# A change to a kernel

A Trainium2 kernel in Tile. Each change is traced through the code before it is run; then its result is given, and at the end why.

## The inputs

From the reference program:

~~~python
kernel_name = 'mk_seq_preln_d1_jaxref_r4_29c9e0'
_drawn_inputs = setup_inputs
def setup_inputs(seed: int=0):
    np.random.seed(seed)
    _w = jnp.asarray
    def _L0_attn_setup():
        import jax, jax.numpy as jnp
        import numpy as np
        NUM_HEADS = 16
        def _l2_normalize_complex(z):
            n = jnp.sqrt(jnp.sum(jnp.abs(z) ** 2, axis=-1, keepdims=True))
            return z / n
        key = jax.random.key(seed)
        k1, k2, k3, k4 = jax.random.split(key, 4)
        B, S, D = (4, 1024, 512)
        scale = 1.0 / np.sqrt(D)
        return {'x': jax.random.normal(k1, (B, S, D), dtype=jnp.float32), 'W_q': jax.random.normal(k2, (D, D), dtype=jnp.float32) * scale, 'W_kv': jax.random.normal(k3, (D, D), dtype=jnp.float32) * scale, 'W_o': jax.random.normal(k4, (D, D), dtype=jnp.float32) * scale}
    _L0_attn_in = _L0_attn_setup()
    def _L0_ffn_setup():
        import jax, jax.numpy as jnp
        import numpy as np
        B, S, H, I = (1, 64, 512, 1536)
        def _quantized_matmul(x, w, scale):
            wq = w.astype(jnp.float8_e4m3fn).astype(x.dtype)
            y = jnp.einsum('bsi,io->bso', x, wq)
            return y * scale
        key = jax.random.key(seed)
        ks = jax.random.split(key, 7)
        return {'x': jax.random.normal(ks[0], (B, S, H), dtype=jnp.float32), 'gate_w': jax.random.normal(ks[1], (H, I), dtype=jnp.float32) * 0.02, 'up_w': jax.random.normal(ks[2], (H, I), dtype=jnp.float32) * 0.02, 'down_w': jax.random.normal(ks[3], (I, H), dtype=jnp.float32) * 0.02, 'gate_scale': jax.random.uniform(ks[4], (I,), dtype=jnp.float32, minval=0.5, maxval=1.5), 'up_scale': jax.random.uniform(ks[5], (I,), dtype=jnp.float32, minval=0.5, maxval=1.5), 'down_scale': jax.random.uniform(ks[6], (H,), dtype=jnp.float32, minval=0.5, maxval=1.5)}
    _L0_ffn_in = _L0_ffn_setup()
    _d = {'L0_attn_x': _L0_attn_in['x'], 'L0_attn_W_q': _L0_attn_in['W_q'], 'L0_attn_W_kv': _L0_attn_in['W_kv'], 'L0_attn_W_o': _L0_attn_in['W_o'], 'L0_ffn_gate_w': _L0_ffn_in['gate_w'], 'L0_ffn_up_w': _L0_ffn_in['up_w'], 'L0_ffn_down_w': _L0_ffn_in['down_w'], 'L0_ffn_gate_scale': _L0_ffn_in['gate_scale'], 'L0_ffn_up_scale': _L0_ffn_in['up_scale'], 'L0_ffn_down_scale': _L0_ffn_in['down_scale']}
    _x0 = _d['L0_attn_x']
    _d['L0_attn_x'] = jax.random.normal(jax.random.fold_in(jax.random.key(seed), 1), (4, 512, 512), dtype=_x0.dtype)
    del _x0
    return _d
def setup_inputs(seed=0):
    import zlib
    import numpy as np
    out = dict(_drawn_inputs(seed))
    spreads = {}
    factors = {}
    for name, (base, spread) in spreads.items():
        noise = np.random.default_rng([zlib.crc32(name.encode()), seed]).standard_normal(out[name].shape)
        drawn = base * np.exp(spread * noise) if base else spread * noise
        out[name] = jnp.asarray(drawn.astype(out[name].dtype))
    for name, factor in factors.items():
        out[name] = (out[name] * factor).astype(out[name].dtype)
    return out
~~~

## The kernel

This version passes the check below.

~~~python
from contextlib import ExitStack
import concourse.bass as bass
import concourse.tile as tile
from concourse import mybir
from concourse._compat import with_exitstack
F32 = mybir.dt.float32
I32 = mybir.dt.int32
F32R = mybir.dt.float32r
AF = mybir.ActivationFunctionType
ALU = mybir.AluOpType
AX = mybir.AxisListType
PSUM = bass.MemoryType.PSUM
P = 128
HD = 32
HK = HD // 2
EPS = 1e-5
E4M3_MIN_NORMAL = 2.0**-6
E4M3_OVERFLOW = 464.0
ROUNDER = 1.5 * 2.0**20
DOWN = 2.0**-40
HUGE = 3.0e38
@with_exitstack
def tile_fft_attention_then_fp8_ffn(
    ctx: ExitStack,
    tc: tile.TileContext,
    x: bass.AP,
    w_q: bass.AP,
    w_kv: bass.AP,
    w_oT: bass.AP,
    gate_w: bass.AP,
    up_w: bass.AP,
    down_w: bass.AP,
    gate_scale: bass.AP,
    up_scale: bass.AP,
    down_scale: bass.AP,
    tables: bass.AP,
    out: bass.AP,
):
    nc = tc.nc
    B, S, D = x.shape
    FF = gate_w.shape[1]
    H = D // HD
    KC = D // P
    MC = FF // P
    TC = S // P
    NB = FF // S
    ctx.enter_context(tc.manual_schedule())
    const = ctx.enter_context(tc.tile_pool(name="const", bufs=1))
    big = ctx.enter_context(tc.tile_pool(name="big", bufs=6))
    work = ctx.enter_context(tc.tile_pool(name="work", bufs=2))
    ps = ctx.enter_context(tc.tile_pool(name="ps", bufs=2, space=PSUM))
    dram = ctx.enter_context(tc.tile_pool(name="dram", bufs=1, space=bass.MemoryType.DRAM))
    chunks = [(b, c) for b in range(B) for c in range(TC)]
    N = len(chunks)
    tab = const.tile([P, 5, P], F32, name="tab")
    nc.sync.dma_start(tab[:, :2, :], tables[:, :2, :])
    fwd, ident, inv, tri, ones = (tab[:, i, :] for i in range(5))
    xt = {}
    def load_x(i):
        b, c = chunks[i]
        t = work.tile([P, D], F32, tag="x", name=f"x_{b}_{c}", bufs=6)
        nc.sync.dma_start(t, x[b, c * P : (c + 1) * P, :])
        xt[i] = t
    def big_tile(name, dtype=F32):
        return big.tile([P, KC, D], dtype, tag="big", name=name)
    raw = []
    for i, w in enumerate((w_q, w_kv, w_oT)):
        t = big_tile(f"raw{i}")
        for j in range(KC):
            nc.sync.dma_start(t[:, j, :], w[j * P : (j + 1) * P, :])
            if (i, j) == (0, 1):
                load_x(0)
        raw.append(t)
        if i == 0:
            load_x(1)
        elif i == 1:
            nc.sync.dma_start(tab[:, 2:, :], tables[:, 2:, :])
            load_x(2)
    gus = const.tile([P, 2, MC], F32, name="gus")
    dsc = const.tile([P, D], F32, name="dsc")
    nc.scalar.dma_start(gus[:, 0, :], gate_scale)
    nc.scalar.dma_start(gus[:, 1, :], up_scale)
    nc.scalar.dma_start(dsc, down_scale.partition_broadcast(P))
    nhalf = const.tile([P, H], F32, name="nhalf")
    nc.gpsimd.memset(nhalf, -0.5)
    tri_r = const.tile([P, P], F32R, name="tri_r")
    ones_r = const.tile([P, P], F32R, name="ones_r")
    wg = const.tile([P, KC, FF], F32R, name="wg")
    wu = const.tile([P, KC, FF], F32R, name="wu")
    wd = const.tile([P, MC, D], F32R, name="wd")
    y_all = dram.tile([B, TC, P, D], F32, name="y_all")
    wq = big_tile("wq")
    wkv = big_tile("wkv")
    wo = big_tile("wo")
    def fold_in(w, r):
        pw = [ps.tile([P, D], F32, tag="acc", name=f"pw{i}", bufs=4) for i in range(KC)]
        for j in range(KC):
            for i in range(KC):
                nc.tensor.matmul(
                    pw[i][:, j * P : (j + 1) * P],
                    lhsT=r[:, j, i * P : (i + 1) * P],
                    rhs=fwd,
                    start=True,
                    stop=True,
                )
        for i in range(KC):
            (nc.scalar.copy, nc.vector.tensor_copy)[i % 2](w[:, i, :], pw[i])
    def fold_out(w, r):
        for j in range(KC):
            pw = ps.tile([P, D], F32, tag="acc", name="pw", bufs=4)
            nc.tensor.matmul(pw, lhsT=inv, rhs=r[:, j, :], start=True, stop=True)
            nc.scalar.copy(w[:, j, :], pw)
    QN = 1024
    QH = QN // D
    units = []
    for n in range(NB):
        for dst, src in ((wg, gate_w), (wu, up_w), (wd, down_w)):
            for k in range(0, KC, QH):
                if src is down_w:
                    to = dst[:, n * KC + k : n * KC + k + QH, :]
                else:
                    to = dst[:, k : k + QH, n * D : (n + 1) * D]
                units.append((to, src, n, k))
    staged = {}
    quant = {}
    def load_unit(u):
        _, src, n, k = units[u]
        if k == 0:
            t = big_tile("rawf")
            if src is down_w:
                rows = src[n * KC * P : (n + 1) * KC * P, :]
            else:
                rows = src[:, n * D : (n + 1) * D]
            nc.sync.dma_start(t, rows.rearrange("(k p) n -> p k n", p=P))
            staged[u] = staged[u + 1] = t
    def quant_abs(u):
        if u >= len(units):
            return
        k = units[u][3]
        w = staged[u][:, k : k + QH, :]
        a = work.tile([P, QH, D], F32, tag="qa", name=f"qa_{u}")
        nc.scalar.activation(a, w, AF.Abs, scale=DOWN)
        quant[u] = (w, a)
    def quant_step(u):
        if u not in quant:
            return
        w, a = quant[u]
        m = work.tile([P, QH, D], F32, tag="qm", name=f"qm_{u}", bufs=1)
        nc.vector.tensor_scalar(
            m.bitcast(I32), a.bitcast(I32), 0x7F800000, None, ALU.bitwise_and
        )
        nc.gpsimd.tensor_scalar(a, a, -E4M3_OVERFLOW * DOWN, HUGE, ALU.add, ALU.mult)
        quant[u] = (w, a, m)
    def quant_floor(u):
        if u in quant:
            _, a, m = quant[u]
            nc.vector.scalar_tensor_tensor(m, a, E4M3_MIN_NORMAL * DOWN, m, ALU.max, ALU.max)
    def quant_round(u):
        if u in quant:
            w, a, m = quant.pop(u)
            nc.vector.scalar_tensor_tensor(a, m, ROUNDER / DOWN, w, ALU.mult, ALU.add)
            nc.vector.scalar_tensor_tensor(
                units[u][0], m, -ROUNDER / DOWN, a, ALU.mult, ALU.add
            )
    def stats(src, name):
        st = work.tile([P, 6], F32, tag="st6", name=f"st_{name}", bufs=3)
        nc.vector.bn_stats(st, src)
        mv = work.tile([P, 2], F32, tag="mv", name=f"mv_{name}", bufs=5)
        nc.vector.bn_aggr(mv, st)
        rstd = work.tile([P, 1], F32, tag="rstd", name=f"rstd_{name}", bufs=5)
        nc.gpsimd.tensor_scalar(rstd, mv[:, 1:2], EPS, None, ALU.add)
        nc.gpsimd.tensor_tensor(rstd, rstd, nhalf[:, 0:1], ALU.pow)
        return mv, rstd
    def normed(src, mv_rstd, name):
        mv, rstd = mv_rstd
        xn = work.tile([P, D], F32, tag="xn", name=f"xn_{name}", bufs=3)
        nc.vector.tensor_scalar(xn, src, mv[:, 0:1], rstd, ALU.subtract, ALU.mult)
        return xn
    def transpose(src, name):
        pt = ps.tile([P, KC, P], F32, tag="tp", name=f"pt_{name}")
        for k in range(KC):
            nc.tensor.transpose(pt[:, k, :], src[:, k * P : (k + 1) * P], ident)
        return pt
    def heads(t):
        return t.rearrange("p (h f) -> p h f", f=HD)
    st_x, xns, xnTs, pqs, rns, qns, kns, sums, cums, qvs, qvTs, pos = ({} for _ in range(12))
    def nm(i):
        return "%d_%d" % chunks[i]
    def x_stats(i):
        st_x[i] = stats(xt[i], f"a{nm(i)}")
    def x_norm(i):
        xns[i] = normed(xt[i], st_x.pop(i), f"a{nm(i)}")
    def x_transpose(i):
        pt = transpose(xns.pop(i), f"a{nm(i)}")
        xnTs[i] = work.tile([P, KC, P], F32, tag="T", name=f"xnT_{nm(i)}", bufs=3)
        nc.scalar.copy(xnTs[i], pt)
    def spectrum(i, j):
        if j == 1:
            pqs[i] = {}
        pq = ps.tile([P, D], F32, tag="acc", name=f"pq{j}_{nm(i)}", bufs=4)
        w = (wq, wkv)[j]
        for k in range(KC):
            nc.tensor.matmul(
                pq, lhsT=xnTs[i][:, k, :], rhs=w[:, k, :], start=k == 0, stop=k == KC - 1
            )
        pqs[i][j] = pq
    def norms(i, j):
        sq = work.tile([P, D], F32, tag="tmp", name=f"sq{j}_{nm(i)}")
        nc.scalar.activation(sq, pqs[i][j], AF.Square)
        ss = work.tile([P, H], F32, tag=f"ss{j}", name=f"ss{j}_{nm(i)}")
        nc.vector.tensor_reduce(ss, heads(sq), AX.X, ALU.add)
        rns[i, j] = work.tile([P, H], F32, tag=f"rn{j}", name=f"rn{j}_{nm(i)}")
        nc.gpsimd.tensor_tensor(rns[i, j], ss, nhalf, ALU.pow)
    def scaled(i, j, t):
        nc.vector.tensor_tensor(
            heads(t),
            heads(pqs[i][j]),
            rns[i, j].unsqueeze(2).to_broadcast([P, H, HD]),
            ALU.mult,
        )
    def k_scaled(i):
        kn = work.tile([P, D], F32, tag="kn", name=f"kn_{nm(i)}", bufs=3)
        scaled(i, 1, kn)
        kh = work.tile([P, D], F32R, tag="kh", name=f"kh_{nm(i)}", bufs=3)
        kl = work.tile([P, D], F32R, tag="kl", name=f"kl_{nm(i)}", bufs=3)
        nc.scalar.copy(kh, kn)
        kns[i] = (kn, kh, kl)
    def k_low(i):
        kn, kh, kl = kns[i]
        nc.vector.tensor_tensor(kl, kn, kh.bitcast(F32), ALU.subtract)
    def q_scaled(i):
        qns[i] = work.tile([P, D], F32, tag="qn", name=f"qn_{nm(i)}")
        scaled(i, 0, qns[i])
    def k_sum(i):
        c = chunks[i][1]
        if c == 0:
            sums[i + 1] = kns[i]
        elif c + 1 < TC:
            s = work.tile([P, D], F32, tag="ksum", name=f"ksum_{nm(i)}")
            nc.gpsimd.tensor_tensor(s, sums[i][0], kns[i][0], ALU.add)
            sh = work.tile([P, D], F32R, tag="sh", name=f"sh_{nm(i)}")
            sl = work.tile([P, D], F32R, tag="sl", name=f"sl_{nm(i)}")
            nc.scalar.copy(sh, s)
            sums[i + 1] = (s, sh, sl)
    def k_sum_low(i):
        if 0 < chunks[i][1] < TC - 1:
            s, sh, sl = sums[i + 1]
            nc.vector.tensor_tensor(sl, s, sh.bitcast(F32), ALU.subtract)
    def running(i):
        cum = ps.tile([P, D], F32, tag="b", name=f"cum_{nm(i)}")
        parts = [(tri_r, v) for v in kns[i][1:]]
        if chunks[i][1] > 0:
            parts = [(ones_r, v) for v in sums[i][1:]] + parts
        for n, (w, v) in enumerate(parts):
            nc.tensor.matmul(cum, lhsT=w, rhs=v, start=n == 0, stop=n == len(parts) - 1)
        cums[i] = cum
    def products(i):
        qn, cum = qns.pop(i), cums.pop(i)
        qv = work.tile([P, D], F32, tag="qv", name=f"qv_{nm(i)}")
        cross = work.tile([P, D], F32, tag="cross", name=f"cross_{nm(i)}", bufs=1)
        qh, ch, xh = heads(qn), heads(cum), heads(cross)
        nc.vector.tensor_tensor(qv, qn, cum, ALU.mult)
        nc.vector.tensor_tensor(xh[:, :, :HK], qh[:, :, :HK], ch[:, :, HK:], ALU.mult)
        nc.vector.tensor_tensor(xh[:, :, HK:], qh[:, :, HK:], ch[:, :, :HK], ALU.mult)
        qvs[i] = (qv, cross)
    def combined(i):
        qv, cross = qvs[i]
        vh, xh = heads(qv), heads(cross)
        nc.gpsimd.tensor_tensor(
            vh[:, :, 1:HK], vh[:, :, 1:HK], vh[:, :, HK + 1 :], ALU.subtract
        )
        nc.gpsimd.tensor_tensor(
            vh[:, :, HK + 1 :], xh[:, :, 1:HK], xh[:, :, HK + 1 :], ALU.add
        )
    def v_transpose(i):
        pt = transpose(qvs.pop(i)[0], f"v{nm(i)}")
        qvTs[i] = work.tile([P, KC, P], F32, tag="T", name=f"qvT_{nm(i)}", bufs=3)
        nc.scalar.copy(qvTs[i], pt)
    def project(i):
        po = ps.tile([P, D], F32, tag="b", name=f"po_{nm(i)}")
        qvT = qvTs.pop(i)
        for k in range(KC):
            nc.tensor.matmul(
                po, lhsT=qvT[:, k, :], rhs=wo[:, k, :], start=k == 0, stop=k == KC - 1
            )
        pos[i] = po
    def finish(i):
        b, c = chunks[i]
        y = xt.pop(i)
        nc.vector.tensor_tensor(y, pos.pop(i), y, ALU.add)
        nc.sync.dma_start(y_all[b, c], y)
    ys, yhs, yls, st_y = {}, {}, {}, {}
    def load_y(b):
        ys[b] = big_tile(f"ys_{b}")
        nc.sync.dma_start(ys[b], y_all[b].rearrange("c p d -> p c d"))
    def y_stats(b, c):
        st_y[b, c] = stats(ys[b][:, c, :], f"f{b}_{c}")
    def y_norm(b, c):
        if c == 0:
            yhs[b] = big_tile(f"yh_{b}", F32R)
            yls[b] = big_tile(f"yl_{b}", F32R)
        xns["y", b, c] = normed(ys[b][:, c, :], st_y.pop((b, c)), f"f{b}_{c}")
    def y_transpose(b, c):
        pt = transpose(xns.pop(("y", b, c)), f"f{b}_{c}")
        s = slice(c * P, (c + 1) * P)
        hi, lo = yhs[b][:, :, s], yls[b][:, :, s]
        nc.scalar.copy(hi, pt)
        nc.vector.tensor_tensor(lo, pt, hi.bitcast(F32), ALU.subtract)
    def ffn(b, on_pe, behind):
        yh, yl = yhs.pop(b), yls.pop(b)
        y = ys.pop(b)
        fused = {}
        pd = []
        for m in range(MC + 1):
            if m < MC:
                pgu = []
                for j, w in enumerate((wg, wu)):
                    p = ps.tile([P, S], F32, tag="b", name=f"gu{j}_{b}_{m}")
                    for k in range(KC):
                        for v in (yh, yl):
                            nc.tensor.matmul(
                                p,
                                lhsT=w[:, k, m * P : (m + 1) * P],
                                rhs=v[:, k, :],
                                start=k == 0 and v is yh,
                                stop=k == KC - 1 and v is yl,
                            )
                    pgu.append(p)
                g = work.tile([P, S], F32, tag="tmp", name=f"g_{b}_{m}")
                nc.scalar.activation(g, pgu[0], AF.Silu, scale=gus[:, 0, m : m + 1])
                f = work.tile([P, S], F32, tag="qn", name=f"f_{b}_{m}")
                nc.vector.scalar_tensor_tensor(
                    f, pgu[1], gus[:, 1, m : m + 1], g, ALU.mult, ALU.mult
                )
                fh = work.tile([P, S], F32R, tag="kh", name=f"fh_{b}_{m}", bufs=3)
                fl = work.tile([P, S], F32R, tag="kl", name=f"fl_{b}_{m}", bufs=3)
                nc.scalar.copy(fh, f)
                nc.vector.tensor_tensor(fl, f, fh.bitcast(F32), ALU.subtract)
                fused[m] = (fh, fl)
                on_pe(m)
            if m > 0:
                for c in range(TC):
                    if m == 1:
                        pd.append(ps.tile([P, D], F32, tag="acc", name=f"pd_{b}_{c}", bufs=4))
                    for v in fused[m - 1]:
                        nc.tensor.matmul(
                            pd[c],
                            lhsT=v[:, c * P : (c + 1) * P],
                            rhs=wd[:, m - 1, :],
                            start=m == 1 and v is fused[m - 1][0],
                            stop=m == MC and v is fused[m - 1][1],
                        )
            if m < MC:
                behind(m)
        for c in range(TC):
            o = work.tile([P, D], F32, tag="x", name=f"o_{b}_{c}", bufs=6)
            nc.vector.tensor_tensor(o, pd[c], dsc, ALU.mult)
            nc.gpsimd.tensor_tensor(o, o, y[:, c, :], ALU.add)
            nc.sync.dma_start(out[b, c * P : (c + 1) * P, :], o)
    U1 = 12
    def at(f, i, *more):
        if 0 <= i < N:
            f(i, *more)
    x_stats(0)
    x_norm(0)
    fold_in(wq, raw[0])
    x_transpose(0)
    x_stats(1)
    x_norm(1)
    fold_in(wkv, raw[1])
    nc.vector.tensor_copy(tri_r, tri)
    nc.vector.tensor_copy(ones_r, ones)
    Y0 = N - TC
    for i in range(N):
        u = i - 1
        yc = 2 * (i - Y0)
        at(spectrum, i, 1)
        if i == 0:
            fold_out(wo, raw[2])
        if i < U1:
            load_unit(i)
        if i == Y0 - 2:
            load_y(0)
        at(finish, i - 3)
        at(load_x, i + 3)
        at(q_scaled, i - 1)
        at(k_scaled, i - 1)
        at(k_sum, i - 1)
        at(k_low, i - 1)
        if u < U1:
            quant_step(u)
        at(norms, i, 1)
        at(x_transpose, i + 1)
        at(v_transpose, i - 2)
        for c in range(max(yc, 0), min(yc + 2, TC)):
            y_stats(0, c)
        for c in range(max(yc - 4, 0), min(yc - 2, TC)):
            y_transpose(0, c)
        at(x_stats, i + 2)
        at(spectrum, i, 0)
        at(k_sum_low, i - 1)
        if u < U1:
            quant_floor(u)
            quant_round(u)
        if u + 1 < U1:
            quant_abs(u + 1)
        at(norms, i, 0)
        at(running, i - 1)
        at(x_norm, i + 2)
        for c in range(max(yc - 2, 0), min(yc, TC)):
            y_norm(0, c)
        at(products, i - 1)
        at(combined, i - 1)
        at(project, i - 2)
    for u in range(U1, len(units)):
        load_unit(u)
    finish(N - 3)
    q_scaled(N - 1)
    k_scaled(N - 1)
    k_low(N - 1)
    for b in range(B):
        def on_pe(m, b=b):
            if b == 0 and m == 0:
                v_transpose(N - 2)
                running(N - 1)
                products(N - 1)
                combined(N - 1)
                project(N - 2)
            if b == 0 and m == 1:
                finish(N - 2)
                v_transpose(N - 1)
            c = m - 8
            if b + 1 < B and 0 <= c < TC:
                y_transpose(b + 1, c)
        def behind(m, b=b):
            if b == 0:
                if m == 1:
                    project(N - 1)
                    finish(N - 1)
                u = U1 + m - 1
                if u - 1 >= U1:
                    quant_floor(u - 1)
                    quant_round(u - 1)
                if U1 <= u < len(units):
                    quant_abs(u)
                    quant_step(u)
            if b + 1 < B:
                if m == 4:
                    load_y(b + 1)
                if 0 <= m - 7 < TC:
                    y_norm(b + 1, m - 7)
                if 0 <= m - 6 < TC:
                    y_stats(b + 1, m - 6)
        ffn(b, on_pe, behind)
def _tables():
    import numpy as np
    n = np.arange(HD)[:, None]
    k = np.arange(1, HK)[None, :]
    a = 2.0 * np.pi * ((n * k) % HD) / HD
    one, alt = np.ones((HD, 1)), 1.0 - 2.0 * (n % 2)
    rt = 1.0 / np.sqrt(HD)
    fwd = np.concatenate([one * rt, np.cos(a) / 4, alt * rt, np.sin(a) / 4], axis=1)
    inv = np.concatenate([one, np.cos(a), alt, np.sin(a)], axis=1) / HD
    t = np.zeros((P, 5, P), np.float32)
    t[:, 0] = np.kron(np.eye(P // HD), fwd)
    t[:, 1] = np.eye(P)
    t[:, 2] = np.kron(np.eye(P // HD), inv)
    t[:, 3] = np.triu(np.ones((P, P)))
    t[:, 4] = 1.0
    return t
def kernel(**inputs):
    import numpy as np
    import concourse.bacc as bacc
    from concourse.bass_utils import run_bass_kernel_spmd
    def chunked(v):
        return np.ascontiguousarray(np.asarray(v).reshape(-1, P).T)
    given = {k: np.asarray(v) for k, v in inputs.items()}
    sent = {
        "x": given["L0_attn_x"],
        "w_q": given["L0_attn_W_q"],
        "w_kv": given["L0_attn_W_kv"],
        "w_oT": given["L0_attn_W_o"].T,
        "gate_w": given["L0_ffn_gate_w"],
        "up_w": given["L0_ffn_up_w"],
        "down_w": given["L0_ffn_down_w"],
        "gate_scale": chunked(given["L0_ffn_gate_scale"]),
        "up_scale": chunked(given["L0_ffn_up_scale"]),
        "down_scale": given["L0_ffn_down_scale"],
        "tables": _tables(),
    }
    nc = bacc.Bacc("TRN2", target_bir_lowering=False, num_devices=1)
    arrays, args = {}, []
    for name, a in sent.items():
        a = np.ascontiguousarray(a)
        arrays[f"in_{name}"] = a
        args.append(
            nc.dram_tensor(f"in_{name}", a.shape, mybir.dt.from_np(a.dtype), kind="ExternalInput").ap()
        )
    args.append(nc.dram_tensor("out_0", given["L0_attn_x"].shape, F32, kind="ExternalOutput").ap())
    with tile.TileContext(nc) as tc:
        tile_fft_attention_then_fp8_ffn(tc, *args)
    r = run_bass_kernel_spmd(nc, [arrays], core_ids=[0])
    return r.results[0]["out_0"]
~~~

## The check

Each version is built for the chip and then run in the instruction-level simulator with its race detector on. The run must end, and the outputs must be finite and agree with the reference within bounds. A version can fail by a data race, a semaphore race, a deadlock, NaN or inf, wrong values, a read of memory that it has not written, or a refusal by the build. The simulator fills memory that was never written with NaN and refuses most reads of bytes that still belong to an earlier tile. Tile gives a tile its slot at its first write; tiles of one tag take their slots in the order in which the code first writes them, while other ready work may be reordered; a deadlock over slots is found when the kernel is built.

## Change 1, to the kernel above

~~~diff
--- before.py
+++ after.py
@@ -155,13 +155,15 @@
         if u in quant:
             _, a, m = quant[u]
             nc.vector.scalar_tensor_tensor(m, a, E4M3_MIN_NORMAL * DOWN, m, ALU.max, ALU.max)
-    def quant_round(u):
+    def quant_round(u, part=None):
         if u in quant:
-            w, a, m = quant.pop(u)
-            nc.vector.scalar_tensor_tensor(a, m, ROUNDER / DOWN, w, ALU.mult, ALU.add)
-            nc.vector.scalar_tensor_tensor(
-                units[u][0], m, -ROUNDER / DOWN, a, ALU.mult, ALU.add
-            )
+            w, a, m = quant[u]
+            if part != 1:
+                nc.vector.scalar_tensor_tensor(a, m, ROUNDER / DOWN, w, ALU.mult, ALU.add)
+            if part != 0:
+                nc.vector.scalar_tensor_tensor(
+                    units[u][0], m, -ROUNDER / DOWN, a, ALU.mult, ALU.add
+                )
     def stats(src, name):
         st = work.tile([P, 6], F32, tag="st6", name=f"st_{name}", bufs=3)
         nc.vector.bn_stats(st, src)
@@ -183,7 +185,9 @@
         return pt
     def heads(t):
         return t.rearrange("p (h f) -> p h f", f=HD)
-    st_x, xns, xnTs, pqs, rns, qns, kns, sums, cums, qvs, qvTs, pos = ({} for _ in range(12))
+    st_x, xns, xnTs, pqs, sss, rns, qns, kns, sums, cums, qvs, qvTs, pos = (
+        {} for _ in range(13)
+    )
     def nm(i):
         return "%d_%d" % chunks[i]
     def x_stats(i):
@@ -204,13 +208,15 @@
                 pq, lhsT=xnTs[i][:, k, :], rhs=w[:, k, :], start=k == 0, stop=k == KC - 1
             )
         pqs[i][j] = pq
-    def norms(i, j):
+    def squares(i, j):
         sq = work.tile([P, D], F32, tag="tmp", name=f"sq{j}_{nm(i)}")
         nc.scalar.activation(sq, pqs[i][j], AF.Square)
         ss = work.tile([P, H], F32, tag=f"ss{j}", name=f"ss{j}_{nm(i)}")
         nc.vector.tensor_reduce(ss, heads(sq), AX.X, ALU.add)
+        sss[i, j] = ss
+    def norms(i, j):
         rns[i, j] = work.tile([P, H], F32, tag=f"rn{j}", name=f"rn{j}_{nm(i)}")
-        nc.gpsimd.tensor_tensor(rns[i, j], ss, nhalf, ALU.pow)
+        nc.gpsimd.tensor_tensor(rns[i, j], sss.pop((i, j)), nhalf, ALU.pow)
     def scaled(i, j, t):
         nc.vector.tensor_tensor(
             heads(t),
@@ -306,7 +312,7 @@
         hi, lo = yhs[b][:, :, s], yls[b][:, :, s]
         nc.scalar.copy(hi, pt)
         nc.vector.tensor_tensor(lo, pt, hi.bitcast(F32), ALU.subtract)
-    def ffn(b, on_pe, behind):
+    def ffn(b, on_pe, between, behind):
         yh, yl = yhs.pop(b), yls.pop(b)
         y = ys.pop(b)
         fused = {}
@@ -335,6 +341,7 @@
                 fh = work.tile([P, S], F32R, tag="kh", name=f"fh_{b}_{m}", bufs=3)
                 fl = work.tile([P, S], F32R, tag="kl", name=f"fl_{b}_{m}", bufs=3)
                 nc.scalar.copy(fh, f)
+                between(m)
                 nc.vector.tensor_tensor(fl, f, fh.bitcast(F32), ALU.subtract)
                 fused[m] = (fh, fl)
                 on_pe(m)
@@ -371,53 +378,73 @@
     nc.vector.tensor_copy(tri_r, tri)
     nc.vector.tensor_copy(ones_r, ones)
     Y0 = N - TC
+    turn = [0] + list(range(2, U1 + 1))
     for i in range(N):
-        u = i - 1
+        u = turn.index(i) if i in turn else None
         yc = 2 * (i - Y0)
         at(spectrum, i, 1)
         if i == 0:
+            load_unit(0)
             fold_out(wo, raw[2])
-        if i < U1:
-            load_unit(i)
+            squares(0, 1)
+            quant_abs(0)
         if i == Y0 - 2:
             load_y(0)
         at(finish, i - 3)
         at(load_x, i + 3)
-        at(q_scaled, i - 1)
         at(k_scaled, i - 1)
         at(k_sum, i - 1)
+        if u:
+            quant_step(u)
         at(k_low, i - 1)
-        if u < U1:
-            quant_step(u)
+        if i > 0:
+            squares(i, 1)
         at(norms, i, 1)
         at(x_transpose, i + 1)
         at(v_transpose, i - 2)
-        for c in range(max(yc, 0), min(yc + 2, TC)):
-            y_stats(0, c)
         for c in range(max(yc - 4, 0), min(yc - 2, TC)):
             y_transpose(0, c)
         at(x_stats, i + 2)
+        for c in range(max(yc, 0), min(yc + 2, TC)):
+            y_stats(0, c)
+        at(q_scaled, i - 1)
         at(spectrum, i, 0)
         at(k_sum_low, i - 1)
-        if u < U1:
+        if u:
             quant_floor(u)
             quant_round(u)
-        if u + 1 < U1:
-            quant_abs(u + 1)
-        at(norms, i, 0)
+        squares(i, 0)
         at(running, i - 1)
         at(x_norm, i + 2)
         for c in range(max(yc - 2, 0), min(yc, TC)):
             y_norm(0, c)
         at(products, i - 1)
         at(combined, i - 1)
+        norms(i, 0)
+        if u == 0:
+            quant_step(u)
+            quant_floor(u)
+            quant_round(u)
+        if i + 1 in turn:
+            u = turn.index(i + 1)
+            load_unit(u)
+            quant_abs(u)
         at(project, i - 2)
     for u in range(U1, len(units)):
         load_unit(u)
     finish(N - 3)
-    q_scaled(N - 1)
     k_scaled(N - 1)
     k_low(N - 1)
+    q_scaled(N - 1)
+    parts = []
+    for u in range(U1, len(units)):
+        parts += [(quant_step, u), (quant_floor, u), (quant_round, u, 0), (quant_round, u, 1)]
+    def next_part():
+        if parts:
+            f, *of = parts.pop(0)
+            if f is quant_step:
+                quant_abs(of[0])
+            f(*of)
     for b in range(B):
         def on_pe(m, b=b):
             if b == 0 and m == 0:
@@ -432,18 +459,16 @@
             c = m - 8
             if b + 1 < B and 0 <= c < TC:
                 y_transpose(b + 1, c)
+        def between(m, b=b):
+            if b == 0 and m > 0:
+                next_part()
         def behind(m, b=b):
             if b == 0:
                 if m == 1:
                     project(N - 1)
                     finish(N - 1)
-                u = U1 + m - 1
-                if u - 1 >= U1:
-                    quant_floor(u - 1)
-                    quant_round(u - 1)
-                if U1 <= u < len(units):
-                    quant_abs(u)
-                    quant_step(u)
+                for _ in range(3 if m == 0 else 2):
+                    next_part()
             if b + 1 < B:
                 if m == 4:
                     load_y(b + 1)
@@ -451,7 +476,7 @@
                     y_norm(b + 1, m - 7)
                 if 0 <= m - 6 < TC:
                     y_stats(b + 1, m - 6)
-        ffn(b, on_pe, behind)
+        ffn(b, on_pe, between, behind)
 def _tables():
     import numpy as np
     n = np.arange(HD)[:, None]
~~~

### Trace

**Step 1. Hunks in order.**
- `quant_round` gains `part`; the `pop` becomes an index. Tiles: `rawf`, `qa` (2 slots), `qm` (1 slot).
- A dict `sss` is added, with 13 names and `range(13)`.
- `norms` is split: `squares` (tags `tmp`, `ss0`, `ss1`) and `norms` (tags `rn0`, `rn1`, Pool).
- `ffn` gains `between(m)`, placed between the `fh` copy and the `fl` subtract.
- Main loop: `turn` maps trips to units; `load_unit`, `quant_*`, `q_scaled`, `y_stats` and `norms(i, 0)` move. Tags: `big` (6), `acc` (4), `mv`/`rstd` (5), `qn`.
- Tail: `q_scaled(N - 1)` moves after `k_low`; units 12 to 17 become a list `parts`, drained by `between` and `behind`.

**Step 2. Constants and names.** B=4, TC=4, N=16, KC=4, MC=12, NB=3, QH=2, so there are 18 units; Y0=12. The unpacking on the left holds st_x, xns, xnTs, pqs, sss, rns, qns, kns, sums, cums, qvs, qvTs, pos: 13, which matches. `f, *of = parts.pop(0)` gives `of` = [u] or [u, part]; `f(*of)` fits every signature.

**Step 3. Does `turn` reach each unit once?** `turn` = [0,2,...,12], length 12. Trip 0 gives u=0; trip 1 gives None; trip 2 gives 1; trip 7 gives 6; trip 12 gives 11; trips 13 to 15 give None. `if u:` skips both 0 and None. Unit 0: abs early in trip 0, then step, floor and round under `if u == 0`. At the end of trip 1, `load_unit(1)` has k=2 and loads nothing, but `staged[1]` was set by `load_unit(0)`; `quant_abs(1)` follows. At the end of trip 11, u=11 is prepared and trip 12 finishes it. Each unit gets one abs, one step, one floor and one full round (`part=None` satisfies both tests). Leaving the entry in `quant` repeats nothing, since no later call names that unit.

**Step 4. Who writes `sss` before its pop?** Trip 0: `squares(0, 1)` inside `if i == 0`, after `spectrum(0, 1)`; then `norms(0, 1)` pops it. Trips above 0: `if i > 0: squares(i, 1)` directly before `norms`. `squares(i, 0)` comes after `spectrum(i, 0)`, and `norms(i, 0)` later in the same trip. `q_scaled(i - 1)` reads `rns[i-1, 0]` set the trip before; the last is read after the loop. Every key is present.

**Step 5. Can `acc` run out now that `q_scaled` is later?** At trip i the live tiles are pq1 and pq0 of i-1 and pq1 of i: three. `k_scaled(i-1)` ends one; `q_scaled(i-1)` is written before `spectrum(i, 0)`. The fourth slot is available even without it. In trip 0, pq1_0 is held while the four `pw` tiles of `fold_out` pass through the other three, each ended by a scalar copy written before anything waiting on pq1_0. No cycle.

**Step 6. `big`, six slots, with `rawf` of unit 0 now before `wo`.** First writes: raw0, raw1, raw2, wq, wkv, rawf0 fill six. `wo` then needs raw0, whose readers are the matmuls of `fold_in(wq, raw[0])`, earlier on the PE. Later three slots serve the loop, beside wq, wkv and wo. rawf2 arrives at the end of trip 2, rawf4 at the end of trip 4, rawf6 of 6, rawf8 of 8.

Trip 10 calls `load_y(0)` before `load_unit(10)`, the reverse of before. By then units 6 and 7 are done (trips 7 and 8); live are rawf8 and ys_0, and then rawf10: six in all. rawf10 ends at trip 12; `yh_0` and `yl_0` are first written at trip 14 (yc=4). With ys_0 that again makes six.

**Step 7. The tail of `big`.** rawf12 and rawf14 take the slots of wq and wkv, whose last readers are the spectra of chunk 15. rawf16 needs `wo`, ended by `project(N - 1)` in `behind(1)`. Does anything before that point need rawf16? That depends on `parts`.

There are 24 parts, taken three at m=0 and three at each later m (one in `between`, two in `behind`). Numbers by m: m=0 takes 0–2, m=1 3–5, m=2 6–8, m=5 15–17, m=7 21–23. `quant_abs(16)` is part 16, in `behind(5)`, well after `project(15)`. `quant_abs(14)` is part 8, in `behind(2)`. The sync queue stalled at rawf16 holds back the later `y_all` stores, but `project(15)` needs none of them: its inputs are on chip and `finish` adds in place. It drains.

`load_y(1)` at m=4 takes the slot of rawf12, whose last read (unit 13, round part 0) is part 6, m=2. `yh_1` and `yl_1` are first written at m=8; rawf14 ends at part 14 (m=4) and rawf16 at part 22 (m=7). Six again.

**Step 8. Are the weights written before they are read?** Units 0 to 11 cover blocks n=0 and n=1, hence m=0..7, and end at trip 12. Units 12 to 15 write wg and wu columns 1024 to 1535, first read at m=8; they end with part 15, m=5. Units 16 and 17 write wd rows 8 to 11, first read at m=9; they end with part 23, m=7. All precede their reads in program order, so Tile can record the dependency.

**Step 9. The single `qm` slot and split rounds.** `quant_step(13)` (part 4) follows round part 1 of unit 12 (part 3) on VectorE, so `m` is free. Part 0 writes `a` and part 1 reads it; the next `quant_abs` is traced only after, with a second `qa` slot besides. The arithmetic is unchanged.

**Step 10. Does `between` make a wait cycle?** At m=1, VectorE runs a round before the `fl` subtract; at m=2, part 6 likewise. At m=4 part 12 is abs plus step: ScalarE runs Abs after the `fh` copy, from rawf14, already loaded. At m=6 part 18 is a round. A floor waits on Pool's `a`, and Pool's earlier `combined(15)` depends on `products(15)`, written in `on_pe(0)`, before part 0. No engine waits on its own later work.

**Step 11. Statistics slots and Pool order.** At trip 13 live `mv` are y0, y1, x15, y2, y3: five of five, with x14 ended at trip 12. `xn` holds x15, y0, y1: three of three, as x14 was transposed earlier that trip. Pool runs `norms(i, 0)` after `combined(i-1)`, whose inputs come from `products(i-1)`; that uses `q_scaled(i-1)`, fed a trip earlier. The chain only goes backward.

**Step 12. Legality.** No new operand form appears: `squares` still reads PSUM on ScalarE, and Pool works on SBUF only, as the Trainium skill's PSUM page demands. No SBUF tag grows.

**Step 13. Weighing.** No fault was found. The riskiest new access is the reordered use of `big` at trip 10 and in the tail; it is closed by unit 7 ending at trip 8 and by `project(N - 1)` in `behind(1)` preceding part 16. The forecast is a pass.

Verdict before the run: it passes the check (chance of passing: 90 in 100).

### Result

The version passed the check.

## Why change 1 passed

A near version deadlocked:

~~~text
DeadlockException: Deadlock detected!
Tile yl_1_1896 (needed by I-1939, InstTensorTensor from kernel.py::314) is waiting for a slot of tag 'big' of pool 'big' (bufs=6); all of that tag's slots are held by rawf_1521, yh_0_1334, yh_1_1895, yl_0_1335, ys_0_995, ys_1_1763.
If the tiles on a line above must be live at the same time, raise bufs= for their tag or give some of them another tag.
  line 526, in kernel: with tile.TileContext(nc) as tc:
~~~

From that version to this one:

~~~diff
--- before.py
+++ after.py
@@ -468,6 +468,5 @@
                     project(N - 1)
                     finish(N - 1)
-                if m > 0:
-                    next_part()
+                for _ in range(3 if m == 0 else 2):
                     next_part()
             if b + 1 < B:
~~~

The tightest place is the tail of tag `big`, six slots. At m=8 `on_pe` calls `y_transpose(1, 0)`, which first writes `yh_1` and `yl_1`. `yh_0`, `yl_0`, `ys_0` and `ys_1` are still needed, so both new tiles fit only if the last `rawf` is finished. Its last reader is `quant_round(17, 0)`, part 22 of 0 to 23.

`for _ in range(3 if m == 0 else 2):` takes three parts at m=0; with the one in `between`, each later m takes three more. Parts 21 to 23 therefore fall at m=7, with part 22 in `behind(7)`, before the m=8 transposes.

The near version's `if m > 0:` took nothing at m=0. There parts 18 to 20 fall at m=7, 21 in `between(8)`, and 22 and 23 in `behind(8)`, after `y_transpose(1, 0)`. The subtract into `lo` waits for the slot, and the round that would free it stands later on VectorE, whose instructions `tc.manual_schedule()` keeps in the order written. The message lists exactly those holders: `rawf_1521`, `yh_0_1334`, `yh_1_1895`, `yl_0_1335`, `ys_0_995`, `ys_1_1763`. The message gives no unit, but by the order of the parts `rawf_1521` is the tile of units 16 and 17: in the near version the other two tail tiles are last read at part 6 (m=3) and part 14 (m=5).

The rule, from the message and the code: under `tc.manual_schedule()`, a tile's last reader must not stand behind the write that waits for its slot on the same engine. A write on another queue may come first in the code if the last reader waits, by data or by its engine's order, neither for it nor for anything held back behind it, as the load of units 16 and 17 does before `project(N - 1)`.

The trace in hindsight. The forecast was right. Step 7 decided it, by numbering the parts and setting "rawf16 at part 22 (m=7)" against `yh_1` and `yl_1` first written at m=8. Step 13 names trip 10 and `project(N - 1)` as the riskiest closures; the near version shows that part 22 was a tight place too: issued three parts later, it falls behind the write and the build deadlocks. The result settles the `big` and `acc` slot doubts of steps 5 to 7 and the wait cycle of step 10 for the build and simulator; a run on a chip is not run. No step rested on left-out lines.

To carry over. When work is cut into parts drained at fixed points under `tc.manual_schedule()`, number the part that last reads a pooled tile, find the trip where it is issued, including the first trip's quota, and check that it comes before any write on the same engine that needs that slot.
